# A change to a kernel

A Trainium2 kernel in raw Bass. Each change is traced through the code before it is run; then its result is given, and at the end why.

## The inputs

The reference program's inputs, by name, type and shape:

~~~text
x: float32 [16, 512, 128]
adj: float32 [512, 512]
L0_gnn_Wg0: float32 [128, 128]
L0_gnn_bg0: float32 [128]
L0_gnn_Wg1: float32 [128, 128]
L0_gnn_bg1: float32 [128]
L0_gnn_Wih: float32 [4, 512, 128]
L0_gnn_Whh: float32 [4, 512, 128]
L0_gnn_bih: float32 [4, 512]
L0_gnn_bhh: float32 [4, 512]
L1_gnn_alpha_train: float32 [512]
L1_gnn_w: float32 [128, 128]
L1_gnn_d: float32 [128]
L1_gnn_fc_in_w: float32 [128, 128]
L1_gnn_fc_in_b: float32 [128]
L2_gnn_W1: float32 [128, 128]
L2_gnn_b1: float32 [128]
L2_gnn_W2: float32 [128, 128]
L2_gnn_b2: float32 [128]
L3_gnn_W_lin: float32 [128, 128]
L3_gnn_W_val: float32 [128, 128]
L3_gnn_a: float32 [4, 32]
L3_gnn_W_out: float32 [128, 128]
L3_gnn_src: int32 [256]
L3_gnn_dst: int32 [256]
~~~

## The kernel

This version passes the check below. Parts that the changes do not touch are left out, as marked.

~~~python
from contextlib import ExitStack
import concourse.bass as bass
import numpy as np
from concourse import mybir
F32 = mybir.dt.float32
I32 = mybir.dt.int32
ALU = mybir.AluOpType
ACT = mybir.ActivationFunctionType
AX = mybir.AxisListType
ds = bass.ds
P = 128
N = 512
C = N // P
B = 16
D = 128
# ... lines 16 to 18 left out
    def __init__(self, eng, sem, lag=0):
        self.eng, self.sem, self.lag, self.n = eng, sem, lag, 0
# ... lines 21 to 28 left out
    def wait(self, back=0):
# ... lines 30 to 41 left out
def take(eng, sem, n=1):
    eng.wait_ge(sem, n)
    eng.sem_inc(sem, -n)
def allocators(nc, ctx):
    def sb(name, shape, dt=F32):
        return ctx.enter_context(nc.sbuf_tensor(name, shape, dt))
    def ps(name, shape, dt=F32):
        return ctx.enter_context(nc.psum_tensor(name, shape, dt))
    def sem(name):
        return ctx.enter_context(nc.semaphore(name))
    return sb, ps, sem
def laplacian(nc, k, adj):
    with ExitStack() as ctx:
        sb, ps, sem = allocators(nc, ctx)
# ... lines 56 to 74 left out
        def _(pool):
            link = Link(pool, pool_link)
            link(pool.memset(k.ones[:], 1.0))
            pool.affine_select(out=k.ident[:], in_=k.ones[:], compare_op=ALU.is_equal, fill=0.0, base=0,
# ... lines 79 to 84 left out
        def _(pe):
            pe.wait_ge(adj_loaded, 16)
            pe.wait_ge(consts, 3)
            for c in range(C):
                if c >= 2:
                    pe.wait_ge(turn_used, c - 1)
                for r in range(C):
                    last = pe.transpose(turned[:, c % 2, r * P:(r + 1) * P],
                                        k.adj[:, r, c * P:(c + 1) * P], k.ident[:])
                last.then_inc(turn_ready, 1)
            pe.wait_ge(diag_ready, C)
            for c in range(C):
                last = pe.matmul(dinv_row[:, c * P:(c + 1) * P], k.ones[:], dsel[:, c, :], start=True, stop=True)
# ... lines 98 to 103 left out
        def _(dve):
# ... lines 105 to 109 left out
            for c in range(C):
                link(dve.tensor_tensor(dsel[:, c, :], k.adj[:, c, c * P:(c + 1) * P], k.ident[:], ALU.mult))
# ... lines 112 to 130 left out
            for c in range(C):
                dve.tensor_scalar(dsel[:, c, :], k.ident[:], inv[:, c:c + 1], None, ALU.mult).then_inc(diag_ready, 1)
# ... lines 133 to 139 left out
            for c in range(C):
                here = k.neg[:, c, c * P:(c + 1) * P]
                link(dve.scalar_tensor_tensor(out=here, in0=k.ident[:], scalar=tmp[:, c:c + 1], in1=here,
                                              op0=ALU.mult, op1=ALU.add))
NB = 32
def tridiagonal(nc, k):
    with ExitStack() as ctx:
        sb, ps, sem = allocators(nc, ctx)
# ... lines 148 to 207 left out
        sgn, q, nb, half, tau, tau2, hk, v1, tv1 = (sc[:, i:i + 1] for i in range(9))
# ... lines 209 to 236 left out
        def _(pe):
            def panel(c0, base, steps):
# ... lines 239 to 241 left out
                def norm_sums():
                    take(pe, xx_ready)
                    pe.matmul(totals[:, 0:2], k.ones[:], xx_sum[:], start=True, stop=True).then_inc(sums_ready, 1)
                for _, count, h in steps_of(steps):
                    with pe.Fori(0, count) as _:
# ... lines 247 to 250 left out
                        for c in range(c0, C):
                            last = pe.matmul(pairs(coef, h), xezv[:, 0, c:c + 1].broadcast_to([P, P]), wv(c, h),
# ... lines 253 to 256 left out
                        for c in near:
                            last = pe.matmul(pairs(row_e, h), xezv[:, 1, c:c + 1].broadcast_to([P, P]), wv(c, h),
# ... lines 259 to 268 left out
                        pe.matmul(totals[:, 2:4], k.ones[:], pp_sum[:], start=True, stop=True).then_inc(dot_ready, 1)
                take(pe, grown)
                for i in range(2):
                    for c in range(c0, C):
                        last = pe.transpose(change[:, i, c * P:(c + 1) * P], window(c, i), k.ident[:])
# ... lines 274 to 280 left out
            for c in range(C):
                pe.matmul(change[:, 0, c * P:(c + 1) * P], k.ones[:], first[:, c, 0:P], start=True, stop=True)
            pe.matmul(change[:, 1, 0:P], k.ones[:], first[:, 0, P:2 * P], start=True, stop=True).then_inc(set_up, 1)
        @block.scalar
        def _(act):
            link = Link(act, act_link)
            act.wait_ge(set_up, 5)
            act.nop().then_inc(v_kept, 1)
            def panel(c0, base, steps):
                v = xezv[:, 3, c0:C]
                with act.Fori(0, steps) as j:
                    row = base + j
                    take(act, sums_ready)
                    act.activation(root[:], square, ACT.Sqrt, bias=tiny[:]).then_inc(root_ready, 1)
                    take(act, tau_ready)
                    act.copy(vwv[:, c0:C, ds(j, 1), 0:3:2].rearrange("p c o t -> p c (o t)"),
                             v.unsqueeze(2).broadcast_to([P, C - c0, 2])).then_inc(v_spread, 1)
                    link(act.activation(k.off[:, ds(row, 1)], nb, ACT.Copy, scale=-1.0))
                    link(act.copy(k.tau[:, ds(row, 1)], tau))
                    link(act.copy(k.refl[:, c0:C, ds(row, 1)], v.unsqueeze(2)))
                    act.nop().then_inc(v_kept, 1)
                    link.restart()
                take(act, turned_ready)
                act.copy(wv_t[:, c0 * P:N], change[:, 1, c0 * P:N]).then_inc(sides_ready, 1)
            panels(act, panel)
        @block.vector
        def _(dve):
# ... lines 308 to 312 left out
            def panel(c0, base, steps):
# ... lines 314 to 318 left out
                def scaled(out, h, row):
                    return dve.tensor_tensor(out[:, c0:C, 0:2 * h].rearrange("p c (j t) -> p c j t", t=2),
                                             vwv[:, c0:C, 0:h, 0:2],
                                             pairs(row, h).unsqueeze(1).broadcast_to([P, n, h, 2]), ALU.mult)
                link.start(dve.memset(vwv[:], 0.0))
                link.start(dve.tensor_copy(e, flat(first[:, c0:C, ds(base, 1)])))
                link.start(dve.tensor_tensor(x, flat(A[:, c0:C, ds(base, 1)]), flat(below[:, c0:C, ds(base, 1)]), ALU.mult))
                link(dve.tensor_copy(a_parts[0], a))
                dve.nop().then_inc(grown, 1)
                dve.nop().then_inc(x_ready, 1)
# ... lines 329 to 331 left out
                dve.nop().then_inc(panel_clear, 1)
                link.restart()
                def step(j, h):
                    row = base + j
                    link.start(dve.tensor_tensor(xx[:, :, c0:C], xezv[:, 0:2, c0:C],
                                                 xezv[:, 0:1, c0:C].broadcast_to([P, 2, n]), ALU.mult))
# ... lines 338 to 357 left out
                    link.start(dve.tensor_tensor(half, alpha, nb, ALU.mult))
# ... lines 359 to 361 left out
                    link.start(dve.tensor_scalar(half, half, square, TINY, ALU.add, ALU.max))
# ... lines 363 to 365 left out
                    link.start(dve.reciprocal(tau, half))
# ... lines 367 to 374 left out
                    link.start(dve.tensor_tensor(ae[:, c0:C], flat(A[:, c0:C, ds(row + 1, 1)]), corr[:, c0:C], ALU.subtract))
# ... lines 376 to 382 left out
                    link(dve.tensor_tensor(pp[:, :, c0:C], xezv[:, 2:4, c0:C],
                                           p[:, c0:C].unsqueeze(1).broadcast_to([P, 2, n]), ALU.mult))
                    dve.tensor_reduce(pp_sum[:], pp[:, :, c0:C], AX.X, ALU.add).then_inc(pp_ready, 1)
                    dve.nop().then_inc(tau_ready, 1)
                    link.start(dve.scalar_tensor_tensor(out=tp[:, c0:C], in0=p[:, c0:C], scalar=tau,
                                                        in1=flat(below[:, c0:C, ds(row, 1)]), op0=ALU.mult, op1=ALU.mult))
                    link(dve.tensor_copy(e, flat(first[:, c0:C, ds(row + 1, 1)])))
                    link.start(dve.scalar_tensor_tensor(out=base_x[:, c0:C], in0=tp[:, c0:C], scalar=v1, in1=ae[:, c0:C],
                                                        op0=ALU.mult, op1=ALU.subtract))
                    link(dve.scalar_tensor_tensor(out=tau_v[:, c0:C], in0=v, scalar=tau,
                                                  in1=flat(below[:, c0:C, ds(row + 1, 1)]), op0=ALU.mult, op1=ALU.mult))
                    link.start(dve.tensor_tensor(base_x[:, c0:C], base_x[:, c0:C], flat(below[:, c0:C, ds(row + 1, 1)]),
# ... lines 395 to 402 left out
                    dve.scalar_tensor_tensor(out=vwv[:, c0:C, ds(j, 1), 1:2].rearrange("p c o t -> p (c o t)"), in0=v,
                                             scalar=hk, in1=tp[:, c0:C], op0=ALU.mult, op1=ALU.add).then_inc(grown, 1)
                    link.wait()
                    dve.nop().then_inc(x_ready, 1)
                for start, count, h in steps_of(steps):
                    unroll = 4 if count % 4 == 0 else 2
                    with dve.Fori(0, count // unroll) as j:
                        for u in range(unroll):
                            step(j * unroll + (start + u), h)
# ... lines 412 to 419 left out
            for c in range(C):
                link(dve.tensor_tensor(first[:, c, 0:P], A[:, c, c * P:(c + 1) * P], k.ident[:], ALU.mult))
            link(dve.tensor_scalar(first[:, 0, P:2 * P], k.ident[:], A[:, C - 1, N - 2:N - 1], None, ALU.mult))
            dve.nop().then_inc(set_up, 1)
# ... lines 424 to 430 left out
def eigenvalues(nc, k):
# ... lines 432 to 435 left out
    with ExitStack() as ctx:
        sb, ps, sem = allocators(nc, ctx)
# ... lines 438 to 478 left out
        def _(pool):
            pool.nop().then_inc(poly_free, 2)
# ... lines 481 to 488 left out
        def _(act):
            act.nop().then_inc(prod_free, 2)
# ... lines 491 to 497 left out
        def _(pe):
            pe.nop().then_inc(sign_free, 2)
# ... lines 500 to 513 left out
            for g in range(C):
                for h in range(2):
                    last = pe.matmul(all_passed[:, g:g + 1], passed[:, h, g * P:(g + 1) * P], k.ones[:, 0:1],
# ... lines 517 to 521 left out
        def _(dve):
            link = Link(dve, dve_link)
            dve.memset(zero[:], 0.0).then_inc(set_up, 1)
            dve.tensor_copy(identb[:], k.ident[:]).then_inc(set_up, 1)
# ... lines 526 to 528 left out
            for way, src in ((0, k.off[:, 0:H - 1]), (1, k.off[:, H:N - 1][:, ::-1])):
                link(dve.scalar_tensor_tensor(out=off2[:, way, 1:H], in0=src, scalar=-1.0, in1=src,
# ... lines 531 to 547 left out
            dve.nop().then_inc(total_clear, 1)
# ... lines 549 to 551 left out
            def sweep():
# ... lines 553 to 555 left out
                with dve.Fori(0, H // BLOCK // 4) as i:
                    for turn in range(4):
                        b = turn % 2
                        for s in range(BLOCK):
                            row = i * (4 * BLOCK) + (turn * BLOCK + s)
                            last = s == BLOCK - 1
                            for way in range(2):
                                pair(dve.scalar_tensor_tensor(out=term[:, way, :], in0=flat, scalar=rows[:, way, ds(row, 1)],
# ... lines 564 to 567 left out
                            for way in range(2):
                                pair(dve.scalar_tensor_tensor(out=poly[:, b, way, s + 2, :], in0=poly[:, b, way, s, :],
                                                              scalar=off2[:, way, ds(row, 1)], in1=term[:, way, :],
# ... lines 571 to 576 left out
                        dve.nop().then_inc(poly_full, 1)
                        newest = poly[:, b, :, BLOCK:BLOCK + 2, :]
                        take(dve, poly_free)
                        pair.now(dve.tensor_tensor(poly[:, 1 - b, :, 0:2, :], newest,
                                                   size[:].bitcast(F32).unsqueeze(2).broadcast_to([P, 2, 2, L]), ALU.mult))
# ... lines 582 to 597 left out
                dve.nop().then_inc(total_clear, 1)
# ... lines 599 to 605 left out
            dve.nop().then_inc(passed_ready, 1)
# ... lines 607 to 610 left out
            with dve.Fori(0, ROUNDS) as _:
                link(dve.tensor_scalar(width[:], width[:], 1.0 / (CUTS + 1), None, ALU.mult))
                link(dve.tensor_scalar(steps[:], k.iota[:, 1:CUTS + 1], width[:], None, ALU.mult))
                link(dve.tensor_tensor(cut[:], steps[:].unsqueeze(1).broadcast_to([P, C, CUTS]),
                                       k.lam[:].unsqueeze(2).broadcast_to([P, C, CUTS]), ALU.add))
                link.restart()
                sweep()
                link(dve.tensor_tensor(fewer[:], count[:].rearrange("p (g j) -> p g j", g=C),
                                       need[:].unsqueeze(2).broadcast_to([P, C, CUTS]), ALU.is_ge))
                link(dve.tensor_reduce(moved[:], fewer[:], AX.X, ALU.add))
                link(dve.scalar_tensor_tensor(out=k.lam[:], in0=moved[:], scalar=width[:], in1=k.lam[:],
                                              op0=ALU.mult, op1=ALU.add))
                link.restart()
            link(dve.tensor_scalar(width[:], width[:], 0.5, None, ALU.mult))
            link(dve.tensor_scalar(k.lam[:], k.lam[:], width[:], None, ALU.add))
STEPS = 8
def diffusion_terms(nc, k):
    dt = 1.0 / STEPS
    from math import comb
    with ExitStack() as ctx:
        sb, ps, sem = allocators(nc, ctx)
        half = sb("half", [P, N])
        keep = sb("keep", [P, N])
        scaled = sb("scaled_w", [P, D])
        W = sb("W", [P, D])
        power = sb("power", [P, STEPS + 1, D])
        pi = sb("pi", [P, STEPS + 1, D])
        dcol = sb("dcol", [P, 1])
        S, q, M = k.S, k.M, k.M
        bank = ps("diff_ps", [P, 8, N])
        sig = sem("alpha_sig")
        pe_done = sem("df_pe")
        dve_link = sem("df_dve")
        block = ctx.enter_context(nc.Block())
        ready = [0]
        @block.vector
        def _(dve):
            link = Link(dve, dve_link)
            dve.wait_ge(sig, 1)
            link(dve.tensor_scalar(half[:], half[:], 0.5 * dt, None, ALU.mult))
            link(dve.tensor_tensor(S[:], k.adj_t[:], half[:].unsqueeze(1).broadcast_to([P, C, N]), ALU.mult))
            link(dve.tensor_scalar(keep[:], half[:], -1.0, 1.0 - dt, ALU.mult, ALU.add))
            for c in range(C):
                here = slice(c * P, (c + 1) * P)
                link(dve.tensor_tensor(keep[:, here], keep[:, here], k.ident[:], ALU.mult))
                link(dve.tensor_tensor(S[:, c, here], S[:, c, here], keep[:, here], ALU.add))
            link(dve.tensor_scalar(dcol[:], k.cols[:, 34:35], 0.0, 1.0, ALU.max, ALU.min))
            link(dve.tensor_scalar(scaled[:], k.sq_t[:, 0, :], dcol[:], dt, ALU.mult, ALU.mult))
            link(dve.tensor_copy(power[:, 0, :], k.ident[:]))
            ready.append(link.n)
            dve.wait_ge(pe_done, 1)
            link(dve.tensor_copy(W[:], bank[:, 0, 0:D]))
            link(dve.tensor_copy(power[:, 1, :], W[:]))
            ready.append(link.n)
            for j in range(2, STEPS + 1):
                dve.wait_ge(pe_done, j)
                link(dve.tensor_copy(power[:, j, :], bank[:, j % 2, 0:D]))
                ready.append(link.n)
            for i in range(STEPS + 1):
                link(dve.tensor_scalar(pi[:, i, :], power[:, STEPS - i, :], float(comb(STEPS, i)), None, ALU.mult))
            link(dve.memset(q[:], 0.0))
            for n in range(STEPS):
                for i in range(STEPS - n):
                    link(dve.scalar_tensor_tensor(out=q[:, i, :], in0=power[:, n, :], scalar=dt * comb(n + i, i),
                                                  in1=q[:, i, :], op0=ALU.mult, op1=ALU.add))
            ready.append(link.n)
            dve.wait_ge(pe_done, STEPS + 1)
            for i in range(STEPS + 1):
                link(dve.tensor_tensor(M[:, i, :], bank[:, 2 + i // 4, (i % 4) * D:(i % 4 + 1) * D], q[:, i, :], ALU.add))
                link(dve.tensor_copy(k.r[:, i, :], bank[0:1, 5 + i // 4, (i % 4) * D:(i % 4 + 1) * D]))
            link(dve.tensor_tensor(M[:, 0, :], M[:, 0, :], k.ident[:], ALU.add))
        @block.scalar
        def _(act):
            act.activation(half[:], k.alpha[:], ACT.Sigmoid).then_inc(sig, 1)
        @block.tensor
        def _(pe):
            pe.wait_ge(dve_link, ready[1])
            pe.matmul(bank[:, 0, 0:D], k.sq_t[:, 0, :], scaled[:], start=True, stop=True).then_inc(pe_done, 1)
            for j in range(2, STEPS + 1):
                pe.wait_ge(dve_link, ready[j])
                pe.matmul(bank[:, j % 2, 0:D], W[:], power[:, j - 1, :], start=True, stop=True).then_inc(pe_done, 1)
            pe.wait_ge(dve_link, ready[STEPS + 2])
            for i in range(STEPS + 1):
                pe.matmul(bank[:, 2 + i // 4, (i % 4) * D:(i % 4 + 1) * D], k.w[:, 4, :], pi[:, i, :], start=True, stop=True)
                last = pe.matmul(bank[0:1, 5 + i // 4, (i % 4) * D:(i % 4 + 1) * D], k.cols[:, 33:34], pi[:, i, :],
                                 start=True, stop=True)
            last.then_inc(pe_done, 1)
def vectors_and_diffusion(nc, k):
# ... lines 699 to 707 stand in the diff
        gam, mask = k.adj, k.u
        low = sb("low", [P, C])
        norm = sb("norm", [P, C])
        root = sb("vroot", [P, C])
        s = sb("s", [P, 24, C])
        one = sb("one", [P, 16])
        root_ready = sem("vroot_ready")
        norm_ready = sem("norm_ready")
        top_ready = sem("top_ready")
        tops_ready = sem("tops_ready")
        dve_link = sem("vec_dve_link")
        block = ctx.enter_context(nc.Block())
        @block.gpsimd
        def _(pool):
            pool.wait_ge(top_ready, 1)
            pool.partition_all_reduce(one[:, 1:2], one[:, 0:1], P, bass.bass_isa.ReduceOp.max).then_inc(tops_ready, 1)
        @block.tensor
# ... lines 725 to 747 stand in the diff
                step(half, STEPS - 1, 0)
# ... lines 749 to 755 stand in the diff
                for j in range(8):
                    g, nt = half * 2 + j // C, j % C
                    take(act, full)
# ... lines 759 to 764 stand in the diff
                with act.Fori(0, (STEPS - 2) // 2 - half) as _:
                    evacuate(half, 0)
                    evacuate(half, 1)
                if half:
                    evacuate(half, 0)
                    act.wait_ge(norm_ready, 1)
                    act.activation(root[:], norm[:], ACT.Sqrt).then_inc(root_ready, 1)
                    evacuate(half, 1)
                evacuate(half, None)
        @block.vector
        def _(dve):
            link = Link(dve, dve_link)
            link(dve.tensor_tensor(k.work[:, 0:N], k.off[:], k.off[:], ALU.mult))
            link(dve.tensor_scalar(k.work[:, 0:N], k.work[:, 0:N], 1e-36, -1.0, ALU.max, ALU.mult))
            link(dve.memset(sq[:], 0.0))
            link(dve.tensor_copy(sq[:, 1:N, 0], k.work[:, 0:N - 1]))
            link(dve.tensor_copy(sq[:, 1:N, 1], k.work[:, 0:N - 1][:, ::-1]))
            lam_all = k.lam[:].unsqueeze(1).broadcast_to([P, N, C])
            link(dve.tensor_tensor(piv[:, :, 0, :], k.diag[:].unsqueeze(2).broadcast_to([P, N, C]), lam_all, ALU.subtract))
            link(dve.tensor_tensor(piv[:, :, 1, :], k.diag[:, ::-1].unsqueeze(2).broadcast_to([P, N, C]), lam_all,
                                   ALU.subtract))
            link.restart()
            per = 7
            pair = Link(dve, dve_link, lag=1)
            with dve.Fori(0, (N - 1) // per) as i:
                for j in range(per):
                    def pivots(way, shift):
                        return piv[:, ds(i * per + (j + shift), 1), way, :].rearrange("p o g -> p (o g)")
                    for way in range(2):
                        pair(dve.reciprocal(rec[:, way, :], pivots(way, 0)))
                    for way in range(2):
                        pair(dve.scalar_tensor_tensor(out=pivots(way, 1), in0=rec[:, way, :],
                                                      scalar=sq[:, ds(i * per + (j + 1), 1), way], in1=pivots(way, 1),
                                                      op0=ALU.mult, op1=ALU.add))
                pair.flush()
                pair.restart()
            top = piv[:, :, 0, :].rearrange("p k g -> p g k")
            bottom = piv[:, ::-1, 1, :].rearrange("p k g -> p g k")
            diag = k.diag[:].unsqueeze(1).broadcast_to([P, C, N])
            offs = k.off[:].unsqueeze(1).broadcast_to([P, C, N])
            link(dve.tensor_tensor(gam[:], top, bottom, ALU.add))
            link(dve.tensor_tensor(gam[:], gam[:], diag, ALU.subtract))
            for g in range(C):
                link(dve.tensor_scalar(gam[:, g, :], gam[:, g, :], k.lam[:, g:g + 1], None, ALU.add))
            link(magnitude(dve, gam[:], gam[:]))
            link(dve.tensor_reduce(low[:], gam[:], AX.X, ALU.min))
            for g in range(C):
                link(dve.tensor_scalar(mask[:, g, :], gam[:, g, :], low[:, g:g + 1], None, ALU.is_le))
            both = piv[:].rearrange("p k t g -> p (k t g)")
            link(dve.tensor_scalar(gam[:].rearrange("p g k -> p (g k)"), both[:, 0:C * N], 0.0, TINY, ALU.is_equal, ALU.mult))
            link(dve.tensor_tensor(both[:, 0:C * N], both[:, 0:C * N], gam[:].rearrange("p g k -> p (g k)"), ALU.add))
            link(dve.tensor_scalar(gam[:].rearrange("p g k -> p (g k)"), both[:, C * N:], 0.0, TINY, ALU.is_equal, ALU.mult))
            link(dve.tensor_tensor(both[:, C * N:], both[:, C * N:], gam[:].rearrange("p g k -> p (g k)"), ALU.add))
            link(dve.reciprocal(both, both))
            up, down = top, bottom
            link(dve.scalar_tensor_tensor(out=up, in0=top, scalar=-1.0, in1=offs, op0=ALU.mult, op1=ALU.mult))
            link(dve.memset(down[:, :, 0:1], 0.0))
            link(dve.scalar_tensor_tensor(out=down[:, :, 1:N], in0=bottom[:, :, 1:N], scalar=-1.0,
                                          in1=k.off[:, 0:N - 1].unsqueeze(1).broadcast_to([P, C, N - 1]),
                                          op0=ALU.mult, op1=ALU.mult))
            for g in range(C):
                link(dve.tensor_tensor_scan(gam[:, g, ::-1], up[:, g, ::-1], mask[:, g, ::-1], 0.0, ALU.mult, ALU.add))
                link(dve.tensor_tensor_scan(k.vec[:, g, :], down[:, g, :], mask[:, g, :], 0.0, ALU.mult, ALU.add))
            link(dve.tensor_tensor(k.vec[:], k.vec[:], gam[:], ALU.add))
            link(dve.tensor_tensor(k.vec[:], k.vec[:], mask[:], ALU.subtract))
            link(dve.tensor_tensor(gam[:], k.vec[:], k.vec[:], ALU.mult))
            dve.tensor_reduce(norm[:], gam[:], AX.X, ALU.add).then_inc(norm_ready, 1)
            dve.tensor_copy(one[:, 0:1], k.lam[:, C - 1:C]).then_inc(top_ready, 1)
            dve.wait_ge(root_ready, 1)
            link(dve.reciprocal(norm[:], root[:]))
            dve.wait_ge(tops_ready, 1)
            tol, se, ae = one[:, 2:3], one[:, 3:4], one[:, 4:5]
            link(dve.tensor_scalar(tol, one[:, 1:2], 1.0, 8.0 * 2.0 ** -24, ALU.add, ALU.mult))
            a, b, c, d, big, want, sign, c128, c384, t1, t2 = (s[:, j, :] for j in range(11))
            def join(m, c):
                link(dve.tensor_scalar(se, k.off[:, m - 1:m], 0.0, 2.0, ALU.is_ge, ALU.mult))
                link(dve.tensor_scalar(se, se, -1.0, None, ALU.add))
                link(dve.tensor_tensor(ae, se, k.off[:, m - 1:m], ALU.mult))
                link(dve.tensor_tensor(a, k.vec[:, :, m - 1], norm[:], ALU.mult))
                link(dve.tensor_tensor(b, k.vec[:, :, m], norm[:], ALU.mult))
# ... lines 845 to 884 left out
def back_transform(nc, k):
    LEVELS = 7
    with ExitStack() as ctx:
        sb, ps, sem = allocators(nc, ctx)
# ... lines 889 to 903 left out
        def _(pool):
            pool.affine_select(out=upper[:], in_=k.ones[:], compare_op=ALU.is_gt, fill=0.0, base=0,
                               pattern=[[1, P]], channel_multiplier=-1).then_inc(consts, 1)
        @block.tensor
        def _(pe):
# ... lines 909 to 913 left out
            for c in range(C):
                for g in range(C):
                    last = pe.transpose(area[:, c, g * P:(g + 1) * P], k.vec[:, g, c * P:(c + 1) * P], k.ident[:])
# ... lines 917 to 922 left out
            for b in range(C):
                last = pe.transpose(area[:, b, 0:P], pw[:, 1, b, :], k.ident[:])
# ... lines 925 to 934 left out
            for b in range(C):
                for c in range(C):
                    last = pe.transpose(area[:, b, c * P:(c + 1) * P], k.refl[:, c, b * P:(b + 1) * P], k.ident[:])
# ... lines 938 to 947 left out
            for i in range(C):
                for c in range(C):
                    last = pe.transpose(area[:, i, c * P:(c + 1) * P], k.u[:, c, i * P:(i + 1) * P], k.ident[:])
            mine(last)
        @block.vector
        def _(dve):
# ... lines 954 to 960 left out
            for c in range(C):
                chain(dve.tensor_tensor(junk[:, c, :], k.tau[:, c * P:(c + 1) * P], k.ident[:], ALU.mult))
# ... lines 963 to 975 left out
            for b in range(C):
                chain(dve.tensor_tensor(inv[:, b, :], pw[:, 0, b, :], k.ident[:], ALU.add))
# ... lines 978 to 1003 left out
def load(nc, k, ins):
    with ExitStack() as ctx:
        sb, ps, sem = allocators(nc, ctx)
# ... lines 1007 to 1034 left out
        def _(pool):
# ... lines 1036 to 1042 left out
            pool.dma_start(k.alpha[:], ins["L1_gnn_alpha_train"].rearrange("(o n) -> o n", o=1)
                           .broadcast_to([P, N])).then_inc(vec, 16)
            for i, name in enumerate(("L3_gnn_src", "L3_gnn_dst")):
                pool.dma_start(k.edge_row[:, i, :], ins[name].rearrange("(o e) -> o e", o=1)
                               .broadcast_to([P, E])).then_inc(vec, 16)
            pool.wait_ge(vec, 16 * 12)
            pool.nop().then_inc(pool_link, 1)
        @block.tensor
        def _(pe):
            pe.wait_ge(loaded, 16 * 11)
            pe.wait_ge(pool_link, 1)
            for j, src in enumerate((wih, whh)):
                if j:
                    pe.wait_ge(used, 1)
                for s in range(4):
                    for g in range(4):
                        last = pe.transpose(area[:, s, g * P:(g + 1) * P], src[:, s * 4 + g, :], k.ident[:])
                last.then_inc(turned, 1)
            pe.wait_ge(used, 2)
            for i in range(4):
                pe.transpose(area[:, 0, i * P:(i + 1) * P], square[:, i, :], k.ident[:])
            pe.transpose(area[:, 1, 0:36], stack[0:36, :], k.ident[0:36, 0:36]).then_inc(turned, 1)
# ... lines 1065 to 1075 left out
def graph_conv(nc, k):
    with ExitStack() as ctx:
        sb, ps, sem = allocators(nc, ctx)
# ... lines 1079 to 1083 left out
        bank = [ps(f"gc{i}", [P, 2, N]) for i in range(4)]
# ... lines 1085 to 1088 left out
        def _(pe):
            for c in range(C):
                last = pe.matmul(bank[3][0:1, 1, :], k.ones[:, 0:1], k.adj_t[:, c, :], start=(c == 0), stop=(c == C - 1))
            last.then_inc(ready[3], 1)
            for i in range(B + 3):
# ... lines 1094 to 1108 left out
                if 0 <= b < B:
# ... lines 1110 to 1112 left out
                    pe.matmul(bank[2][:, b % 2, :], k.ones[0:1, :], bias4[:], start=True, stop=False)
# ... lines 1114 to 1159 left out
def lstms(nc, k):
    with ExitStack() as ctx:
        sb, ps, sem = allocators(nc, ctx)
# ... lines 1163 to 1167 left out
        bank = ps("gate_ps", [P, 2, 4, N])
# ... lines 1169 to 1178 left out
        def windows(s, nb, nw, i, slot, t):
            return k.h[:, ds(i * (2 * nb) + slot * nb, nb), t:t + s * (nw - 1) + 1:s]
        @block.tensor
        def _(pe):
            for s, nb, nw in plan:
# ... lines 1184 to 1202 left out
                for slot in range(2):
                    take(pe, state_ready[slot])
                    pe.nop().then_inc(state_ready[slot], 1)
        @block.scalar
        def _(act):
            for slot in range(2):
                act.nop().then_inc(gates_read[slot], 1)
            for s, nb, nw in plan:
                w = (s - 1) * 4
                n = nb * nw
                with act.Fori(0, B // nb // 2) as _:
                    for t in range(s):
                        for slot in range(2):
                            take(act, gates_ready[slot])
                            gates = [g for g in range(4) if t or g != 1]
                            for g in gates:
                                last = act.activation(gate[:, slot, g, 0:n], bank[:, slot, g, 0:n], FUNCS[g],
                                                      bias=k.gate_bias[:, w + g:w + g + 1])
# ... lines 1221 to 1228 left out
        def _(dve):
            link = Link(dve, dve_link)
            for slot in range(2):
                dve.nop().then_inc(state_ready[slot], 1)
# ... lines 1233 to 1256 left out
def add_turned(nc, k):
    with ExitStack() as ctx:
        _, ps, sem = allocators(nc, ctx)
        bank = ps("turn_back", [P, 4, N])
# ... lines 1261 to 1264 left out
        def _(pe):
            for b in range(B):
                if b >= 4:
                    pe.wait_ge(used, b - 3)
                for c in range(C):
                    last = pe.transpose(bank[:, b % 4, c * P:(c + 1) * P], k.h[:, b, c * P:(c + 1) * P], k.ident[:])
# ... lines 1271 to 1278 left out
def layer_norm(nc, k, tag, out=None):
    R = C * B
    with ExitStack() as ctx:
        sb, _, sem = allocators(nc, ctx)
# ... lines 1283 to 1301 left out
        def _(dve):
            link = Link(dve, dve_link)
            per = lambda t, c: t[:, c * B:(c + 1) * B]
            for c in range(C):
                link(dve.tensor_reduce(per(mean, c), k.x[:, c], AX.X, ALU.add))
                link(dve.tensor_scalar(per(mean, c), per(mean, c), 1.0 / D, None, ALU.mult))
                dve.tensor_tensor(k.x[:, c], k.x[:, c], per(mean, c).unsqueeze(2).broadcast_to([P, B, D]),
# ... lines 1309 to 1315 left out
            for c in range(C):
                link(dve.tensor_tensor(k.x[:, c], k.x[:, c], per(root, c).unsqueeze(2).broadcast_to([P, B, D]),
                                       ALU.mult))
        @block.sync
        def _(sp):
            if out is not None:
# ... lines 1322 to 1325 left out
def turn_x(nc, k):
    with ExitStack() as ctx:
        _, ps, sem = allocators(nc, ctx)
        bank = ps("turn_x", [P, 4, N])
# ... lines 1330 to 1334 left out
        def _(pe):
            for b in range(B):
                if b >= 4:
                    pe.wait_ge((used_dve, used_act)[b % 2], (b - 4) // 2 + 1)
                for c in range(C):
                    last = pe.transpose(bank[:, b % 4, c * P:(c + 1) * P], k.x[:, c, b, :], k.ident[:])
# ... lines 1341 to 1347 left out
        def _(act):
            for b in range(1, B, 2):
                act.wait_ge(ready, b + 1)
                act.copy(k.h[:, b, :], bank[:, b % 4, :]).then_inc(used_act, 1)
def spectral(nc, k):
    with ExitStack() as ctx:
        sb, ps, sem = allocators(nc, ctx)
# ... lines 1355 to 1358 left out
        bank = [ps(f"sp{i}", [P, 2, N]) for i in range(4)]
# ... lines 1360 to 1364 left out
        def _(pe):
            for i in range(B + 2):
# ... lines 1367 to 1381 left out
                if 0 <= b < B:
# ... lines 1383 to 1387 left out
                    pe.matmul(bank[2][:, b % 2, :], k.ones[0:1, :], bias4[:], start=True, stop=False)
# ... lines 1389 to 1392 left out
            for j in range(16):
                g, nt = j // C, j % C
# ... lines 1395 to 1397 left out
                for c in range(C):
                    last = pe.matmul(bank[3][:, j % 2, :], k.u_t[:, c, nt * P:(nt + 1) * P],
# ... lines 1400 to 1403 left out
        def _(dve):
# ... lines 1405 to 1417 left out
            for j in range(16):
                g, nt = j // C, j % C
                dve.wait_ge(ready[3], j + 1)
                to = k.x[:, nt, g * 4:g * 4 + 4, :]
# ... lines 1422 to 1424 left out
        def _(act):
            for b in range(B):
# ... lines 1427 to 1429 left out
                act.activation(hid[:, b % 2, :], bank[1][:, b % 2, :], ACT.Relu, bias=k.cols[:, 32:33])\
# ... lines 1431 to 1434 left out
def attention(nc, k):
    DH = D // HEADS
    with ExitStack() as ctx:
        sb, ps, sem = allocators(nc, ctx)
# ... lines 1439 to 1474 left out
        def _(pe):
# ... lines 1476 to 1492 left out
            for c in range(C):
                last = pe.matmul(area[:, 3, 0:E], k.ones[:], gath[:, c, :], start=(c == 0), stop=(c == C - 1))
# ... lines 1495 to 1570 left out
        def _(dve):
# ... lines 1572 to 1579 left out
            for i in range(2):
                for f in range(EC):
                    link(dve.tensor_tensor(junk[:], edge[:, i, f * P:(f + 1) * P], k.ident[:], ALU.mult))
# ... lines 1583 to 1590 left out
            for h in range(HEADS):
                here = slice(h * DH, (h + 1) * DH)
                link(dve.tensor_copy(a_cols[here, h:h + 1], k.cols[here, 35:36]))
            for h in range(HEADS):
                link(dve.tensor_scalar(a_wide[:, h, :], k.ones[:], a_cols[:, h:h + 1], None, ALU.mult))
# ... lines 1596 to 1603 left out
            dve.nop().then_inc(to_act, 1)
            dve.wait_ge(act_done, 1)
            for f in range(EC):
                link(dve.tensor_tensor(junk[:], log_row[:, f * P:(f + 1) * P], k.ident[:], ALU.mult))
                link(dve.tensor_reduce(log_col[:, f:f + 1], junk[:], AX.X, ALU.add))
            link(dve.tensor_scalar(mask[:], same[:], 1.0, 1e30, ALU.subtract, ALU.mult))
            link(dve.tensor_tensor(mask[:], mask[:], log_row[:].unsqueeze(1).broadcast_to([P, EC, E]), ALU.add))
# ... lines 1611 to 1644 left out
            dve.nop().then_inc(to_act, 1)
# ... lines 1646 to 1651 left out
            for f in range(EC):
                v = val[:, f, :, :].rearrange("p b (h x) -> p (b h) x", x=DH)
                link(dve.tensor_tensor(v, v, score[:, f, :, :].rearrange("p b h -> p (b h)").unsqueeze(2)
                                       .broadcast_to([P, B * HEADS, DH]), ALU.mult))
# ... lines 1656 to 1671 left out
def build(nc, ins, out):
    with ExitStack() as ctx:
        sb, _, sem = allocators(nc, ctx)
        k = Kept()
        k.ones = sb("ones", [P, P])
        k.ident = sb("ident", [P, P])
# ... lines 1678 to 1692 left out
        with ExitStack() as spectrum:
# ... lines 1694 to 1716 left out
            with ExitStack() as terms:
                sb, _, _ = allocators(nc, terms)
                k.S = sb("S", [P, C, N])
                k.M = sb("M", [P, STEPS + 1, D])
                k.r = sb("r", [1, STEPS + 1, D])
# ... lines 1722 to 1744 left out
~~~

## The check

Each version is built for the chip and then run in the instruction-level simulator with its race detector on. The run must end, and the outputs must be finite and agree with the reference within bounds. A version can fail by a data race, a semaphore race, a deadlock, NaN or inf, wrong values, a read of memory that it has not written, or a refusal by the build. The simulator fills memory that was never written with NaN and refuses most reads of bytes that still belong to an earlier tile.

## Change 1, to the kernel above

~~~diff
--- before.py
+++ after.py
@@ -699,9 +699,11 @@
     with ExitStack() as ctx:
         sb, ps, sem = allocators(nc, ctx)
         acc = sb("horner", [P, 2, C, 8, D])
+        bias = sb("horner_bias", [P, 2, C, D])
         bank = ps("horner_ps", [P, 8, N])
         full = sem("horner_full")
         free = sem("horner_free")
+        bias_used = sem("horner_bias_used")
         piv = sb("piv", [P, N, 2, C])
         sq = sb("sq", [P, N, 2])
         rec = sb("rec", [P, 2, C])
@@ -725,23 +727,36 @@
         def _(pe):
             def rows_of(half, j):
                 return half * 2 + j // C, j % C
-            def step(half, i, src):
+            for i in range(STEPS, -1, -1):
+                if i < STEPS:
+                    take(pe, bias_used, C)
+                for nt in range(C):
+                    here = bank[:, nt, 0:D]
+                    last = pe.matmul(here, k.ones[0:1, :], k.r[:, i, :], start=True, stop=(i == STEPS))
+                    if i < STEPS:
+                        for c in range(C):
+                            last = pe.matmul(here, k.S[:, c, nt * P:(nt + 1) * P], bias[:, (i + 1) % 2, c, :],
+                                             start=False, stop=(c == C - 1))
+                    last.then_inc(full, 1)
+            take(pe, bias_used, C)
+            def step(half, i, src, last_step=False):
                 for j in range(8):
                     g, nt = rows_of(half, j)
                     if nt == 0:
                         take(pe, free, C)
                     here = bank[:, j, :]
-                    pe.matmul(here.rearrange("p (b d) -> p b d", d=D), k.ones[0:1, :],
-                              k.r[:, ds(i, 1), :].broadcast_to([1, 4, D]), start=True, stop=False)
+                    if src is not None:
+                        for c in range(C):
+                            pe.matmul(here, k.S[:, c, nt * P:(nt + 1) * P],
+                                      acc[:, src, c, j // C * 4:j // C * 4 + 4, :].rearrange("p b d -> p (b d)"),
+                                      start=(c == 0), stop=False)
+                    if last_step:
+                        pe.matmul(here.rearrange("p (b d) -> p b d", d=D), k.ident[:],
+                                  bias[:, 0, nt:nt + 1, :].broadcast_to([P, 4, D]), start=False, stop=False)
                     for b in range(4):
                         last = pe.matmul(here[:, b * D:(b + 1) * D], k.h[:, g * 4 + b, nt * P:(nt + 1) * P],
                                          k.M[:, ds(i, 1), :].rearrange("p i d -> p (i d)"),
-                                         start=False, stop=(src is None and b == 3))
-                    if src is not None:
-                        for c in range(C):
-                            last = pe.matmul(here, k.S[:, c, nt * P:(nt + 1) * P],
-                                             acc[:, src, c, j // C * 4:j // C * 4 + 4, :].rearrange("p b d -> p (b d)"),
-                                             start=False, stop=(c == C - 1))
+                                         start=(src is None), stop=(src is None or b == 3))
                     last.then_inc(full, 1)
             for half in range(2):
                 step(half, STEPS, None)
@@ -749,7 +764,7 @@
                 with pe.Fori(0, (STEPS - 2) // 2) as n:
                     step(half, n * -2 + (STEPS - 2), 1)
                     step(half, n * -2 + (STEPS - 3), 0)
-                step(half, 0, 1)
+                step(half, 0, 1, last_step=True)
         @block.scalar
         def _(act):
             def evacuate(half, to):
@@ -759,6 +774,10 @@
                     there = k.x[:, nt, g * 4:g * 4 + 4, :] if to is None else acc[:, to, nt, j // C * 4:j // C * 4 + 4, :]
                     act.copy(there, bank[:, j, :].rearrange("p (b d) -> p b d", d=D)).then_inc(free, 1)
             act.nop().then_inc(free, 2 * C)
+            for i in range(STEPS, -1, -1):
+                for nt in range(C):
+                    take(act, full)
+                    act.copy(bias[:, i % 2, nt, :], bank[:, nt, 0:D]).then_inc(bias_used, 1)
             for half in range(2):
                 evacuate(half, 0)
                 evacuate(half, 1)
~~~

### Trace

1. The diff, hunk by hunk.
- Allocations: SBUF `horner_bias`, `[P, 2, C, D]` fp32 (2·4·128·4 = 4 KiB per partition), and semaphore `horner_bias_used`.
- PE: a prologue over i = 8..0 and nt = 0..3 on `bank[:, nt, 0:D]` (PSUM banks 0..3). It reads `k.ones`, `k.r`, `k.S` and `bias`, increments `full`, and takes `bias_used`.
- PE `step`: the row matmul from `k.r` goes. The `k.S` matmuls move ahead of the `k.h`/`k.M` matmuls, with new start/stop flags. A `last_step` identity matmul reads `bias[:, 0]`.
- PE: `step(half, 0, 1, last_step=True)`.
- ACT: a matching loop takes `full`, copies to `bias[:, i % 2, nt, :]` and increments `bias_used`.

2. Does the algebra hold? Before, every step with a source formed H_i = 1·r_i + h·M_i + S-product(H_{i+1}); the first, i = 8, had no S-product. The S-product is linear, so the row parts may run as their own recursion B_i = 1·r_i + S-product(B_{i+1}), with B_8 = 1·r_8, and B_0 added once at the end. The prologue computes that: `k.ones[0:1, :]` against `k.r[:, i, :]` puts r_i on 128 partitions, and `k.S[:, c, nt * P:(nt + 1) * P]` against `bias[:, (i + 1) % 2, c, :]` has the same orientation as the old product with `acc[:, src, c, ...]`. B_0 is the same for every batch, so `broadcast_to([P, 4, D])` over four batches fits, and an identity as stationary operand returns `bias` unchanged. The reordered sums remain fp32.

3. Slots. i = 8 writes `bias[:, 0]`; i = 7 reads (7+1)%2 = 0 and writes 1; i = 6 reads 1 and writes 0; i = 0 reads 1 and writes 0. The last step reads `bias[:, 0, nt:nt + 1, :]`, which holds B_0. All four nt chunks are written before any read, because `take(pe, bias_used, C)` needs four copies. No byte is read unwritten.

4. Semaphore counts. PE increments `full` 9·4 = 36 times in the prologue, and ACT takes 36. ACT increments `bias_used` 36 times; PE takes 4 at i = 7..0 (32) and 4 after the loop (36). Both end the prologue at zero.
First trip: PE at i = 8 waits for nothing and raises `full` to at most 4. ACT copies four tiles, giving `bias_used` = 4. PE takes 4 and runs i = 7. ACT cannot add a fifth `bias_used` until a `full` from i = 7, and PE issues that matmul after its own wait and decrement. The wait for 4 is therefore met only by this trip's copies. i = 4 behaves alike. At i = 0 the closing take drains the last four. There is no cycle: ACT waits only for PE work already released.

5. Can ACT overwrite `bias[:, 0]` at i = 6 while PE still reads it for i = 7? ACT's copy for i = 6, nt = 0 needs the ninth `full`, carried by the last matmul of that tile. The Trainium skill's TensorE page states that matmuls start and complete in program order, so all i = 7 matmuls have finished by then. The same holds for `bias[:, 1]`.

6. PSUM collisions. In one trip PE may write bank 1 while ACT reads bank 0; `bank` is `[P, 8, N]` fp32, so each middle index is a 2 KiB bank of its own. PE returns to bank 0 in the next trip only after all four copies have incremented `bias_used`. At the handover, is `free` enough? `act.nop().then_inc(free, 2 * C)` still gives 8 before ACT has read the prologue, so `take(pe, free, C)` alone would let PE into bank 0 too early. The unconditional `take(pe, bias_used, C)` after the loop closes this: all prologue reads are over before `step` begins.

7. Could a prologue `full` be consumed by `evacuate`, or the reverse? ACT consumes exactly 36 before `evacuate(0, 0)`, and PE raises no step `full` until the last prologue copy is done. Each step still issues eight increments for eight takes, and the `free` protocol is untouched.

8. Accumulation flags in the prologue. At i = 8 one matmul has start and stop. At i < 8, `start=True` on columns 0:128 clears the bank's bits and sets those columns; four matmuls then add, and c = 3 stops. One group at a time is open per bank.

9. Flags in `step` with `src is None`. Each of the four b matmuls has `start=True, stop=True` on its own 128 columns of one bank. Does the second start damage the first block? By the Trainium skill's PSUM page a first matmul clears bits over the bank, not data; each block is complete in one matmul, so nothing accumulates after a clear. ACT reads the data of all four blocks.

10. Flags with a source. c = 0 has `start=True` over `here`, all 512 columns, so every bit is set. c = 1..3 add, the identity matmul adds over 512 columns, and four b matmuls add 128 columns each with `start=False`. The stop comes only at b = 3, covering columns 384:512. Are 0:384 left open? The stop flag has no observable effect on hardware by that PSUM page, and the earlier `src is None` form also closed only through b = 3. The data are complete when `last.then_inc(full, 1)` fires, since `last` is b = 3. In the S loop no `last` is assigned, but the b loop always assigns it.

11. Operand legality. `bias[:, 0, nt:nt + 1, :]` is `[P, 1, D]`, broadcast to `[P, 4, D]`, against an output viewed as `[P, 4, D]`: 512 columns, one bank. `k.r[:, i, :]` is `[1, 128]` with a one-partition stationary `k.ones[0:1, :]`, as the removed matmul had. The ACT copy reads `[P, 128]` fp32 from PSUM and writes SBUF. In the loop, `k.M[:, ds(i, 1), :]` is unchanged, and the prologue's i is a Python integer.

12. Who writes `k.S`, `k.r` and `k.ones` first? `k.S` and `k.r` come from `diffusion_terms`, and the old `step` read the same names at the start of this block, with no wait on their producers inside it. The DVE work here writes `k.adj`, `k.u`, `k.vec`, `k.work` and local tiles, none of them among the prologue's inputs in the printed lines.

13. Deadlock with the DVE part: ACT waits for `norm_ready` only in the second half, after the prologue, and DVE never waits for `bias_used` or `full`. Its waits on `root_ready` and `tops_ready` are unchanged.

14. Space: the growth is 4 KiB per partition. Many `Kept` tiles are allocated in left-out lines, so the total cannot be formed; this remains the only unresolved item.

15. Weighing. No race, miscount or wrong term follows from the printed lines. The riskiest new access is the first `step` writing bank 0 after the prologue, where `free` would not protect ACT's reads; the final `take(pe, bias_used, C)` does. The remaining doubt is SBUF room for 4 KiB. The forecast is a pass.

Verdict before the run: it passes the check (chance of passing: 88 in 100).

### Result

The version passed the check.

## Why change 1 passed

A near version failed with a semaphore race:

~~~text
SemaphoreRace: PE (I-9542) waits for semaphore $186 horner_free >= 4, which can be met by Activation (I-10324) (incremented it to 1), Activation (I-10327) (incremented it to 2), Activation (I-10330) (incremented it to 3), Activation (I-10333) (incremented it to 4) and also by Activation (I-10334) (incremented it to 8): on hardware the wait may pass after either.
~~~

From that version to this one:

~~~diff
--- before.py
+++ after.py
@@ -704,4 +704,5 @@
         full = sem("horner_full")
         free = sem("horner_free")
+        bias_used = sem("horner_bias_used")
         piv = sb("piv", [P, N, 2, C])
         sq = sb("sq", [P, N, 2])
@@ -728,5 +729,6 @@
                 return half * 2 + j // C, j % C
             for i in range(STEPS, -1, -1):
-                take(pe, free, C)
+                if i < STEPS:
+                    take(pe, bias_used, C)
                 for nt in range(C):
                     here = bank[:, nt, 0:D]
@@ -737,4 +739,5 @@
                                              start=False, stop=(c == C - 1))
                     last.then_inc(full, 1)
+            take(pe, bias_used, C)
             def step(half, i, src, last_step=False):
                 for j in range(8):
@@ -771,10 +774,9 @@
                     there = k.x[:, nt, g * 4:g * 4 + 4, :] if to is None else acc[:, to, nt, j // C * 4:j // C * 4 + 4, :]
                     act.copy(there, bank[:, j, :].rearrange("p (b d) -> p b d", d=D)).then_inc(free, 1)
-            act.nop().then_inc(free, C)
+            act.nop().then_inc(free, 2 * C)
             for i in range(STEPS, -1, -1):
                 for nt in range(C):
                     take(act, full)
-                    act.copy(bias[:, i % 2, nt, :], bank[:, nt, 0:D]).then_inc(free, 1)
-            act.nop().then_inc(free, C)
+                    act.copy(bias[:, i % 2, nt, :], bank[:, nt, 0:D]).then_inc(bias_used, 1)
             for half in range(2):
                 evacuate(half, 0)
~~~

The weakest place is the handover from the prologue to `step`. ACT may still be reading banks 0 to 3 for i = 0, while `step(0, STEPS, None)` begins by writing bank 0. `free` cannot guard this, because `act.nop().then_inc(free, 2 * C)` raised it to 8 before any prologue copy. The `take(pe, bias_used, C)` after the prologue loop guards it: only the four copies of i = 0 can make it pass.

The near version put everything on `free`. The copies of i = 0 raised it 1 to 4, and `act.nop().then_inc(free, C)` raised it to 8. The refused wait is likely the first `take(pe, free, C)` in `step`: I-10324 to I-10333 fit the copies and I-10334 the nop.

The rule behind the message: a wait is refused when an increment that it did not count, ordered neither after the wait nor after the increments that it counted, can also meet it, so that on hardware it may pass after either. The Trainium skill's PSUM page gives the reason: a nop increments once earlier instructions are dispatched, not complete. The nop's 4 alone could then release PE while ACT still reads bank 0 (not run on a chip).

The passing version removes that trailing nop and gives the copies their own semaphore. `free` starts with one increment of 8, which covers the first two takes.

The trace in hindsight. The forecast was right. Step 6 decided it: it noticed that `free` already stands at 8 and closed the handover with the unconditional `take(pe, bias_used, C)`. Step 4 supports it with the count of 36 increments against 32 + 4 taken, which recounts correctly, as does the ninth `full` in step 5. Step 12 is loose about the old code: its first call, `step(half, STEPS, None)`, read no `k.S`, which was first read in the following `step` with a source. Step 12 also rests on printed lines only, and step 13's statement that DVE does not wait on `full` or `bias_used` also reaches into the left-out end of the DVE part. Step 14 left the 4 KiB of SBUF open; the result settles that the build has room. The pass also settles, for the simulator only, the doubts about producers in step 12.

To carry over. When a new prologue shares PSUM banks with a loop whose semaphore is pre-credited by a nop, check that the handover wait can pass only after the prologue's own reads have completed. A nop increment behind those reads, with no wait or drain between, does not show that they are complete.
